# A change to a kernel

A Trainium2 kernel in raw Bass. Each change is traced through the code before it is run; then its result is given, and at the end why.

## The inputs

From the reference program:

~~~python
kernel_name = 'mk_gnn_preln_d1_gnn_r8_08bc4e'
_drawn_inputs = setup_inputs
def setup_inputs(seed: int=0):
    np.random.seed(seed)
    _w = jnp.asarray
    def _rec_inputs():
        import jax
        import jax.numpy as jnp
        _gk = jax.random.key(seed)
        x = -0.0003713 + 1 * jax.random.normal(jax.random.fold_in(_gk, 1), (12500, 128), jnp.float32)
        _s = jax.random.randint(jax.random.fold_in(_gk, 2), (200000,), 0, 12500, jnp.int32)
        _d = jax.random.randint(jax.random.fold_in(_gk, 3), (200000,), 0, 12500, jnp.int32)
        _loop = jnp.arange(12500, dtype=jnp.int32)
        src = jnp.concatenate([_s, _d, _loop])
        dst = jnp.concatenate([_d, _s, _loop])
        _o = jnp.argsort(dst, stable=True)
        src = src[_o]
        dst = dst[_o]
        edge_attr_48 = -4.21973e-05 + 0.999841 * jax.random.normal(jax.random.fold_in(_gk, 12), (412500, 48), jnp.float32)
        return (x, src, dst, edge_attr_48)
    x, src, dst, edge_attr_48 = _rec_inputs()
    def _L0_gnn_setup():
        import jax, jax.numpy as jnp
        import numpy as np
        N_NODES = 12500
        N_EDGES = 200000
        NODE_DIM = 128
        EDGE_DIM = 48
        GLOBAL_DIM = 64
        N_GRAPHS = 64
        HIDDEN = 256
        key = jax.random.key(seed)
        ks = jax.random.split(key, 9)
        nodes = jax.random.normal(ks[0], (N_NODES, NODE_DIM), dtype=jnp.float32)
        edges = jax.random.normal(ks[1], (N_EDGES, EDGE_DIM), dtype=jnp.float32)
        edge_index = jax.random.randint(ks[2], (2, N_EDGES), 0, N_NODES, dtype=jnp.int64)
        batch = jnp.sort(jax.random.randint(ks[3], (N_NODES,), 0, N_GRAPHS, dtype=jnp.int64))
        graph_globals = jax.random.normal(ks[4], (N_GRAPHS, GLOBAL_DIM), dtype=jnp.float32)
        in_dim = NODE_DIM + EDGE_DIM + GLOBAL_DIM
        s1 = 1.0 / np.sqrt(in_dim)
        s2 = 1.0 / np.sqrt(HIDDEN)
        W1 = jax.random.uniform(ks[5], (in_dim, HIDDEN), minval=-s1, maxval=s1, dtype=jnp.float32)
        b1 = jax.random.uniform(ks[6], (HIDDEN,), minval=-s1, maxval=s1, dtype=jnp.float32)
        W2 = jax.random.uniform(ks[7], (HIDDEN, NODE_DIM), minval=-s2, maxval=s2, dtype=jnp.float32)
        b2 = jax.random.uniform(ks[8], (NODE_DIM,), minval=-s2, maxval=s2, dtype=jnp.float32)
        return {'nodes': nodes, 'edges': edges, 'edge_index': edge_index, 'batch': batch, 'graph_globals': graph_globals, 'W1': W1, 'b1': b1, 'W2': W2, 'b2': b2}
    _L0_gnn_all = _L0_gnn_setup()
    _L0_gnn_in = {k: v for k, v in _L0_gnn_all.items() if k in ('graph_globals', 'W1', 'b1', 'W2', 'b2')}
    del _L0_gnn_all
    return {'x': x, 'src': src, 'dst': dst, 'edge_attr_48': edge_attr_48, 'L0_gnn_graph_globals': _L0_gnn_in['graph_globals'], 'L0_gnn_W1': _L0_gnn_in['W1'], 'L0_gnn_b1': _L0_gnn_in['b1'], 'L0_gnn_W2': _L0_gnn_in['W2'], 'L0_gnn_b2': _L0_gnn_in['b2']}
def setup_inputs(seed=0):
    import zlib
    import numpy as np
    out = dict(_drawn_inputs(seed))
    spreads = {}
    factors = {'L0_gnn_b1': 4.149}
    for name, (base, spread) in spreads.items():
        noise = np.random.default_rng([zlib.crc32(name.encode()), seed]).standard_normal(out[name].shape)
        drawn = base * np.exp(spread * noise) if base else spread * noise
        out[name] = jnp.asarray(drawn.astype(out[name].dtype))
    for name, factor in factors.items():
        out[name] = (out[name] * factor).astype(out[name].dtype)
    return out
~~~

## The kernel

This version passes the check below. Parts that the changes do not touch are left out, as marked.

~~~python
import concourse.bass as bass
from concourse import mybir
from contextlib import ExitStack
P = 128
EDGES_PER_ROW = 7
WINDOW = 32
F_NODE, F_EDGE, F_GLOBAL, HIDDEN = 128, 48, 64, 256
QUADS = ((0, 4), (4, 4), (8, 4), (12, 4), (16, 3))
QUAD_WINDOW = ((0, 128), (96, 240), (200, 352), (0, 128), (96, 216))
PART_QUADS = ((0, 1, 2), (3, 4))
PART_GROUP = (0, 12)
PART_WINDOW = (352, 216)
PLACE_WIDTH = (38, 32)
GROUPS = 19
NQ = len(QUADS)
LAST_QUADS = ((0, 4), (4, 1))
LAST_GROUPS = 5
TILE = 512
NJ = TILE // P
STACK, STACK_LOW = 112, 64
EPS = 1e-5
class At:
    def __init__(self, c, i=0):
        self.c, self.i = c, i
        self.static = isinstance(i, int)
        self.value = c + 2 * i if self.static else i * 2 + c
        self.parity = c % 2
        self.third = self.value % 3 if self.static else 0
        self.value_is_last = False
    def plus(self, n):
        return At(self.c + n, self.i)
    @property
    def turn(self):
        return self.i + self.c // 2
    def below(self, n):
        return self.static and self.value < n
class Again:
    def __init__(self, tiles, m):
        self.m, self.static, self.parity, self.third = m, False, 0, 0
        self.value = m + tiles
        self.value_is_last = isinstance(m, int)
    def below(self, n):
        return False
def gnn_kernel(nc, x, dst, edges, graph_globals, w1, b1, w2, b2, out):
    fp32, fp32r, i32 = mybir.dt.float32, mybir.dt.float32r, mybir.dt.int32
    ALU = mybir.AluOpType
    ACT = mybir.ActivationFunctionType
    AX = mybir.AxisListType
    nodes, n_edges = x.shape[0], edges.shape[0]
    group_edges = P * EDGES_PER_ROW
    step_edges = group_edges * GROUPS
    full_steps = n_edges // step_edges
    steps = full_steps + 1
    tiles = -(-nodes // TILE)
    last_edge0 = n_edges - LAST_GROUPS * group_edges
    repeated = full_steps * step_edges - last_edge0
    last_width = 2 * P
    last_node0 = nodes - last_width
# ... lines 59 to 62 left out
    ROW = EDGES_PER_ROW * F_EDGE
    STEP_COLS = GROUPS * EDGES_PER_ROW
    n_groups = full_steps * GROUPS + LAST_GROUPS
    first_last = n_groups - LAST_GROUPS
    blocks = -(-n_groups // P)
# ... lines 68 to 70 left out
    n_bases = 2 * steps
    all_adds = 2 * full_steps + 1
    ctx = ExitStack()
    with ctx:
        def sb(name, shape, dt=fp32):
            return ctx.enter_context(nc.sbuf_tensor(name, shape, dt))
        def bank(name):
            return ctx.enter_context(nc.psum_tensor(name, [P, 512], fp32))
        def sem(name):
            return ctx.enter_context(nc.semaphore(name))
# ... lines 81 to 203 left out
        out_ready = sem("out_ready")
        xb_ready = sem("xb_ready")
        out_copied = sem("out_copied")
        out_added = sem("out_added")
# ... lines 208 to 210 left out
        w1_split = sem("w1_split")
        tile_high_ready = sem("tile_high_ready")
        tile_low_ready = sem("tile_low_ready")
        worst_ready = sem("worst_ready")
        worst_shared = sem("worst_shared")
# ... lines 216 to 224 left out
        def last_tile():
            k = At(tiles - 1)
            k.value_is_last = True
            return k
        def quads_of(s):
            return LAST_QUADS if s.static and s.value == steps - 1 else QUADS
        def part_quads(s, h):
            if s.static and s.value == steps - 1:
                return PART_QUADS[0][:len(LAST_QUADS)] if h == 0 else ()
            return PART_QUADS[h]
        def tile_node0(k):
            if k.value_is_last:
                return last_node0
            return (k.m if isinstance(k, Again) else k.value) * TILE
        def tile_strip(k):
            return (k.m if isinstance(k, Again) else k.value) * P
        def strips_of(k):
            return last_width // P if k.value_is_last else NJ
        def agg_tile(k):
            if k.value_is_last:
                return agg[:, :, last_node0 // NJ:nodes // NJ].rearrange("f (b j) a -> f j a b", b=2)
            return agg[:, :, bass.ds(tile_strip(k), P)]
        def sums_tile(k, row):
            sums = tile_sums[k.parity][row:row + F_EDGE, 0:strips_of(k) * P]
            if k.value_is_last:
                return sums.rearrange("f (j a b) -> f j a b", b=2, j=2)
            return sums.rearrange("f (j p) -> f j p", j=NJ)
        def moments_before(k):
            return k.value * NJ - (NJ - last_width // P if isinstance(k, Again) else 0)
        def x_landed(k):
            if isinstance(k, Again):
                return x_in[0], (k.m + (tiles + 1) // 2) * 16 + 16
            return x_in[k.parity], k.turn * 16 + 16
        def general_tiles(eng, body):
            with eng.Fori(0, tiles - 1) as m:
                body(Again(tiles, m))
            body(Again(tiles, tiles - 1))
# ... lines 262 to 264 left out
        def _(sp):
# ... lines 266 to 283 left out
            def load_quad(s, q):
                g0, ng = quads_of(s)[q]
                if not s.below(2):
                    sp.wait_ge(edges_used, s.plus(-2).value * NQ + q + 1)
                e0 = last_edge0 if s.static and s.value == steps - 1 else s.value * step_edges
                src = edge_view[bass.ds((e0 + g0 * group_edges) * F_EDGE, ng * group_edges * F_EDGE)]
                sp.dma_start(edge_buf[s.parity][:, g0:g0 + ng, :],
                             src.rearrange("(g p d) -> p g d", g=ng, p=P)).then_inc(edges_in[s.parity][q], 16)
            def load_part(s, h):
                for q in part_quads(s, h):
                    load_quad(s, q)
            def load_x(k):
                if isinstance(k, Again):
                    sp.wait_ge(normed, k.value)
                    sp.wait_ge(xb_ready, k.value)
                elif not k.below(2):
                    sp.wait_ge(normed, k.value - 1)
                    sp.wait_ge(xb_ready, k.value - 1)
                nj = strips_of(k)
                sp.dma_start(x_buf[k.parity][:, 0:nj, :], x[bass.ds(tile_node0(k), nj * P), :]
                             .rearrange("(p j) f -> p j f", j=nj)).then_inc(x_in[k.parity], 16)
            def store(k):
                sp.wait_ge(out_added, k.value + 1)
                sp.dma_start(out[bass.ds(tile_node0(k), TILE), :].rearrange("(p j) f -> p j f", j=NJ),
                             out_buf[k.parity][:, :, :]).then_inc(stored[k.parity], 16)
            def store_second(k):
                whole = second_rows // 16 * 16
                for r0, r1 in ((0, whole), (whole, second_rows)):
                    sp.dma_start(out[tile_node0(k) + NJ * r0:tile_node0(k) + NJ * r1, :]
                                 .rearrange("(p j) f -> p j f", j=NJ),
                                 out_buf[k.parity][r0:r1, :, :]).then_inc(stored[k.parity], 16)
            def store_last(k, signal):
                sp.dma_start(out[last_node0:, :].rearrange("(p j) f -> p j f", j=last_width // P),
                             out_buf[k.parity][:, 0:last_width // P, :]).then_inc(signal, 16)
            def load_weights():
                sp.wait_ge(stacks_zeroed, 1)
                for row in (0, STACK_LOW):
                    sp.dma_start(w1_edge[row:row + F_EDGE, :], w1[F_NODE:F_NODE + F_EDGE, :])\
                        .then_inc(weights_in, 16)
                sp.dma_start(w1_node[:, :], w1[0:F_NODE, :]).then_inc(weights_in, 16)
                sp.dma_start(w2_sb[:, :, :], w2.rearrange("(c p) n -> p c n", p=P)).then_inc(weights_in, 16)
            def load_bias():
                sp.dma_start(b2_rows[:, :], bass.AP(tensor=b2.tensor, offset=0, ap=[[0, P], [1, F_NODE]]))\
                    .then_inc(b2_in, 16)
                sp.dma_start(w1_global[:, :], w1[F_NODE + F_EDGE:, :]).then_inc(bias_in, 16)
                sp.dma_start(global_col[:, :], graph_globals[0:1, :].rearrange("a g -> g a")).then_inc(bias_in, 16)
                sp.dma_start(b1_col[:, :], b1.rearrange("(c p) -> p c", p=P)).then_inc(bias_in, 16)
# ... lines 331 to 347 left out
                if s + 2 < steps:
                    load_part(At(s + 2), 1)
                if 1 <= s + 1 < blocks:
                    load_dst(s + 1)
            for k in range(steps - 4, tiles - 2):
                store(At(k))
            sp.wait_ge(last_added, 1)
            store_second(At(tiles - 2))
            sp.wait_ge(last_added, 2)
            store_last(last_tile(), last_stored)
            sp.wait_ge(stored[0], 16 * (tiles // 2))
            sp.wait_ge(stored[1], 16 * (tiles // 2) + 16)
            sp.wait_ge(last_stored, 16)
            sp.wait_ge(flag_ready, 1)
            flag = sp.value_load(general_flag[0:1, 0:1], min_val=0, max_val=1)
            with sp.If(flag > 0):
                def load_chunk(n, group0, edge0, ng):
                    sp.wait_ge(general_used, group0 + 1)
                    src = edge_view[bass.ds(edge0 * F_EDGE, ng * group_edges * F_EDGE)]
                    sp.dma_start(edge_buf[0][:, 0:ng, :], src.rearrange("(g p d) -> p g d", g=ng, p=P))\
                      .then_inc(general_edges_in, 16)
                    sp.dma_start(general_dst[:, 0:ng, :], dst[bass.ds(edge0, ng * group_edges)]
                                 .rearrange("(g p r) -> p g r", g=ng, p=P)).then_inc(general_dst_in, 16)
                with sp.Fori(0, tiles) as b:
                    with sp.Fori(0, full_steps) as c:
                        load_chunk(b * steps + c, b * n_groups + c * GROUPS, c * step_edges, GROUPS)
                    load_chunk(b * steps + full_steps, b * n_groups + first_last, last_edge0, LAST_GROUPS)
                def tile(k):
                    load_x(k)
                    if k.value_is_last:
                        sp.wait_ge(out_added, k.value + 1)
                        store_last(k, stored[0])
                    else:
                        store(k)
                general_tiles(sp, tile)
                sp.wait_ge(stored[0], 16 * (tiles // 2 + tiles))
        @block.gpsimd
        def _(pool):
            chain = [0]
            def link(ins):
                chain[0] += 1
                ins.then_inc(places_chain, 1)
                pool.wait_ge(places_chain, chain[0])
            def places():
                pool.wait_ge(consts_ready, 2 * NQ + 8)
                link(pool.tensor_copy(first_rel[:, 0:GROUPS], low_limit[:, :]))
                pool.wait_ge(base_ready, 2)
                link(pool.tensor_copy(base_f[:, :], base_i[:, :]))
                for h, (g0, g1) in enumerate(((0, PART_GROUP[1]), (PART_GROUP[1], GROUPS))):
                    link(pool.tensor_scalar(first_rel[:, g0:g1], ends_i[:, g0:g1, 0], base_f[:, h:h + 1], None,
                                            ALU.subtract))
                link(pool.tensor_tensor(place_rel[:, 0:GROUPS], first_rel[:, 0:GROUPS], low_limit[:, :], ALU.subtract))
                padded = place_rel[:, :].unsqueeze(2).to_broadcast([steps, 4 * NQ, WINDOW])
                steps_ramp = ramp[0:steps, :].unsqueeze(1).to_broadcast([steps, 4 * NQ, WINDOW])
                pool.tensor_tensor(spread[:, :, :, :].rearrange("s q j w -> s (q j) w"), padded, steps_ramp,
                                   ALU.add).then_inc(spread_ready, 1)
            pool.memset(ones[:, :], 1.0).then_inc(ident_ready, 1)
            pool.wait_ge(ident_ready, 1)
            pool.affine_select(out=ident[:, :], in_=ones[:, :], compare_op=ALU.is_equal, fill=0.0,
                               base=0, pattern=[[-1, P]], channel_multiplier=1).then_inc(ident_ready, 1)
            pool.memset(ends_i[:, :, :], 0).then_inc(ends_zeroed, 1)
            pool.memset(eps_col[:, :], EPS).then_inc(eps_ready, 1)
            pool.iota(ramp[:, :], [[1, WINDOW]], base=0, channel_multiplier=0,
                      allow_small_or_imprecise_dtypes=True).then_inc(consts_ready, 1)
            pool.iota(node_ramp[:, :, :], [[1, NJ], [NJ, P]], base=0, channel_multiplier=0,
                      allow_small_or_imprecise_dtypes=True).then_inc(consts_ready, 1)
            pool.memset(place_rel[:, GROUPS:], 0.0).then_inc(consts_ready, 1)
            pool.iota(final_node[:, 0:PART_GROUP[1]], [[0, PART_GROUP[1]]], base=-TILE, channel_multiplier=TILE,
                      allow_small_or_imprecise_dtypes=True).then_inc(consts_ready, 1)
            pool.iota(final_node[:, PART_GROUP[1]:], [[0, GROUPS - PART_GROUP[1]]], base=0, channel_multiplier=TILE,
                      allow_small_or_imprecise_dtypes=True).then_inc(consts_ready, 1)
            pool.iota(base_floor[:, :].rearrange("o (s h) -> o s h", h=2), [[TILE, steps], [TILE, 2]], base=-TILE,
                      channel_multiplier=0, allow_small_or_imprecise_dtypes=True).then_inc(consts_ready, 1)
            pool.affine_select(out=group_live[:, :], in_=ones[0:steps, 0:GROUPS], compare_op=ALU.is_ge, fill=0.0,
                               base=n_groups - 1, pattern=[[-1, GROUPS]], channel_multiplier=-GROUPS)\
                .then_inc(consts_ready, 1)
            for (g0, ng), (low, high) in zip(QUADS, QUAD_WINDOW):
                pool.memset(low_limit[:, g0:g0 + ng], float(low)).then_inc(consts_ready, 1)
                pool.memset(high_limit[:, g0:g0 + ng], float(high - 1)).then_inc(consts_ready, 1)
            pool.memset(violation[:, :], 0.0).then_inc(consts_ready, 1)
            pool.dma_start(step_base_i[0:1, 0:2 * full_steps], bass.AP(
                tensor=dst.tensor, offset=0,
                ap=[[1, 1], [step_edges, full_steps], [PART_GROUP[1] * group_edges, 2]])).then_inc(bases_in, 16)
            for n in range(2):
                pool.dma_start(step_base_i[0:1, 2 * full_steps + n:2 * full_steps + n + 1], bass.AP(
                    tensor=dst.tensor, offset=last_edge0, ap=[[1, 1], [1, 1]])).then_inc(bases_in, 16)
            pool.memset(zeros[:, :], 0.0).then_inc(zeros_ready, 1)
            pool.memset(w1_edge[:, :], 0.0).then_inc(stacks_zeroed, 1)
            for p in range(2):
                pool.memset(tile_sums[p][:, :].bitcast(fp32), 0.0).then_inc(stacks_zeroed, 1)
            places()
            for j in (0, 1):
                pool.memset(agg[:, j, :], 0.0).then_inc(agg_zeroed, 1)
            def x_plus_b2(k):
                if k.below(1):
                    pool.wait_ge(b2_in, 16)
                pool.wait_ge(*x_landed(k))
                if isinstance(k, Again):
                    pool.wait_ge(out_added, k.value)
                elif not k.below(3):
                    pool.wait_ge(out_added, k.value - 2)
                nj = strips_of(k)
                pool.tensor_tensor(xb_buf[k.third][:, 0:nj, :], x_buf[k.parity][:, 0:nj, :],
                                   b2_rows[:, :].unsqueeze(1).to_broadcast([P, nj, F_NODE]),
                                   ALU.add).then_inc(xb_ready, 1)
            def add_out(k):
                pool.wait_ge(out_copied, k.value + 3)
                pool.wait_ge(xb_ready, k.value + 1)
                if isinstance(k, Again):
                    pool.wait_ge(stored[0], (k.m + tiles // 2) * 16)
                elif not k.below(2):
                    pool.wait_ge(stored[k.parity], k.turn * 16)
                nj = strips_of(k)
                pool.tensor_tensor(out_buf[k.parity][:, 0:nj, :], mlp_out[:, 0:nj, :], xb_buf[k.third][:, 0:nj, :],
                                   ALU.add).then_inc(out_added, 1)
            for s in range(steps):
                if s >= 3:
                    add_out(At(s - 3))
                x_plus_b2(last_tile() if s == tiles - 1 else At(s))
            add_out(At(tiles - 3))
            pool.wait_ge(flag_ready, 1)
            flag = pool.value_load(general_flag[0:1, 0:1], min_val=0, max_val=1)
            with pool.If(flag > 0):
                def tile(k):
                    x_plus_b2(k)
                    add_out(k)
                general_tiles(pool, tile)
        @block.scalar
        def _(act):
            def relative(b):
                rows = min(P, n_groups - b * P)
                act.wait_ge(dst_in[b], 16 * ((b * P < first_last) + 3 * (b == blocks - 1)))
                act.wait_ge(rel_turned, 2 * b)
                act.activation(neg_first[0:rows, b:b + 1], dst_rows[0:rows, b, 0:1], ACT.Copy, scale=-1.0)\
                   .then_inc(neg_first_ready, 1)
                act.wait_ge(neg_first_ready, b)
                act.activation(rel_rows[0:rows, :], dst_rows[0:rows, b, 0:group_edges], ACT.Identity,
                               bias=neg_first[0:rows, b:b + 1]).then_inc(rel_rows_ready, 1)
            def copy_rel(b):
                rows = min(P, n_groups - b * P)
                for h, (r0, r1) in enumerate(halves[:1] if b == 0 else halves):
                    act.wait_ge(rel_turned, 2 * b + h + 1)
                    dest = rel[:, b * P * EDGES_PER_ROW:(b * P + rows) * EDGES_PER_ROW]\
                        .rearrange("p (g r) -> p r g", r=EDGES_PER_ROW)[:, r0:r1, :]
                    act.activation(dest, hidden_bank[h][:, 0:(r1 - r0) * P]
                                   .rearrange("p (r g) -> p r g", g=P)[:, :, 0:rows], ACT.Copy)\
                        .then_inc(rel_ready, 2 * steps if (b, h) == (blocks - 1, 1) else 1)
            def copy_sums(s, h):
                quads = part_quads(s, h)
                act.wait_ge(edges_used, s.value * NQ + quads[-1] + 1)
                if s.value > 0:
                    act.wait_ge(window_ready[h], s.value)
                n = len(quads)
                if s.value == 0 and h == 1:
                    act.wait_ge(rest_zeroed, 1)
                act.activation(sums_high[h][:, 0:n, :],
                               group_bank[h][:, 0:n * F_EDGE].rearrange("p (q f) -> p q f", f=F_EDGE),
                               ACT.Copy).then_inc(sums_copied[h], 1)
            def deviate(k):
                nj = strips_of(k)
                act.wait_ge(moments_ready, moments_before(k) + nj)
                act.activation(deviation[:, 0:nj], mean_var[:, 0:nj, 1], ACT.Sqrt, bias=eps_col[:, :])\
                    .then_inc(deviation_ready, 1)
            def normalise(k):
                act.wait_ge(shift_ready, k.value + 1)
                if not k.below(1):
                    act.wait_ge(x_turned, k.value)
                for j in range(strips_of(k)):
                    done = act.activation(normed_x[:, j, :], x_buf[k.parity][:, j, :], ACT.Relu,
                                          bias=shift[:, j:j + 1], scale=inverse[:, j:j + 1])
                done.then_inc(normed, 1)
            def copy_turned(k, from_bank=turned_bank):
                act.wait_ge(x_turned, k.value + 1)
                if isinstance(k, Again):
                    act.wait_ge(hidden_ready, k.value * 2)
                elif not k.below(2):
                    act.wait_ge(hidden_ready, 2 * k.value - 2)
                cols = strips_of(k) * P
                act.activation(normed_t[k.parity][:, 0:cols], from_bank[:, 0:cols], ACT.Copy)\
                   .then_inc(turned_copied, 1)
            def tile_high(k):
                if isinstance(k, Again):
                    act.wait_ge(general_added, 2 * tiles + 1)
                    act.wait_ge(hidden_ready, k.value * 2)
                else:
                    act.wait_ge(agg_added, min(2 * k.value + 3, all_adds) + 3)
                    if not k.below(2):
                        act.wait_ge(hidden_ready, 2 * k.value - 2)
                act.activation(sums_tile(k, 0), agg_tile(k), ACT.Copy).then_inc(tile_high_ready, 1)
            def relu_hidden(k):
                if isinstance(k, Again):
                    act.wait_ge(out_ready, k.value)
                elif not k.below(2):
                    act.wait_ge(out_ready, k.value - 1)
                for c in range(2):
                    act.wait_ge(hidden_ready, k.value * 2 + c + 1)
                    cols = strips_of(k) * P
                    act.activation(hidden[k.parity][:, c, 0:cols], hidden_bank[c][:, 0:cols], ACT.Relu,
                                   bias=hidden_bias[:, c:c + 1]).then_inc(hidden_copied, 1)
            def copy_out(k):
                act.wait_ge(out_ready, k.value + 1)
                if not k.below(1):
                    act.wait_ge(out_added, k.value)
                cols = strips_of(k) * P
                act.activation(mlp_out[:, :, :].rearrange("p j f -> p (j f)")[:, 0:cols], out_bank[:, 0:cols],
                               ACT.Copy).then_inc(out_copied, 1)
            def load_ends(n):
                act.dma_start(ends_i[0:full_steps, :, n:n + 1], bass.AP(
                    tensor=dst.tensor, offset=n * (group_edges - 1),
                    ap=[[step_edges, full_steps], [group_edges, GROUPS], [1, 1]])).then_inc(tables_in[n], 16)
                act.dma_start(ends_i[full_steps:, 0:LAST_GROUPS, n:n + 1], bass.AP(
                    tensor=dst.tensor, offset=last_edge0 + n * (group_edges - 1),
                    ap=[[1, 1], [group_edges, LAST_GROUPS], [1, 1]])).then_inc(tables_in[n], 16)
            act.wait_ge(ends_zeroed, 1)
            load_ends(0)
            act.wait_ge(eps_ready, 1)
            act.activation(deviation[:, 0:1], eps_col[:, :], ACT.Sqrt).then_inc(setup_scalar, 1)
            act.wait_ge(setup_scalar, 1)
            copy_rel(0)
            def zero_strip(j):
                act.wait_ge(zeros_ready, 1)
                act.activation(agg[:, j, :], zeros[:, 0:1].to_broadcast([F_EDGE, strip]), ACT.Copy)\
                   .then_inc(agg_zeroed, 1)
            def split_weights():
                act.wait_ge(weights_in, 4 * 16)
                act.wait_ge(stacks_zeroed, 3)
                act.activation(w1_high[:, :], w1_edge[:, :], ACT.Copy).then_inc(w1_high_ready, 1)
            def bias():
                act.wait_ge(bias_summed, 1)
                for c in range(2):
                    act.activation(hidden_bias[:, c:c + 1], hidden_bank[c][:, 0:1], ACT.Identity,
                                   bias=b1_col[:, c:c + 1]).then_inc(bias_ready, 1)
                act.wait_ge(bias_ready, 2)
# ... lines 581 to 595 left out
            tile_high(At(0))
            for s in range(2, full_steps):
                if s >= 3:
                    copy_out(At(s - 3))
# ... lines 600 to 630 left out
                def tile(k):
                    deviate(k)
                    normalise(k)
                    copy_turned(k)
                    tile_high(k)
                    relu_hidden(k)
                    copy_out(k)
                general_tiles(act, tile)
        @block.vector
        def _(dve):
            chain = [0]
            def link(ins):
                chain[0] += 1
                ins.then_inc(setup_chain, 1)
                dve.wait_ge(setup_chain, chain[0])
            def first_relative():
                dve.wait_ge(dst_in[0], 16)
                dve.tensor_scalar(rel_rows[:, :], dst_rows[:, 0, 0:group_edges], dst_rows[:, 0, 0:1], None,
                                  ALU.subtract).then_inc(rel_rows_ready, 1)
                r0, r1 = halves[1]
                dve.wait_ge(rel_turned, 2)
                dve.tensor_copy(rel[:, 0:P * EDGES_PER_ROW].rearrange("p (g r) -> p r g", r=EDGES_PER_ROW)[:, r0:r1, :],
                                hidden_bank[1][:, 0:(r1 - r0) * P].rearrange("p (r g) -> p r g", g=P))\
                   .then_inc(rel_ready, 1)
            def check_sorted(b):
                rows = min(P, n_groups - b * P)
                link(dve.tensor_tensor_reduce(
                    out=rel_rows[0:rows, :], in0=dst_rows[0:rows, b, 0:group_edges],
                    in1=dst_rows[0:rows, b, 1:], scale=1.0, scalar=-1.0, op0=ALU.subtract, op1=ALU.max,
                    accum_out=violation[0:rows, b:b + 1]))
            def part_bases():
                dve.wait_ge(tables_in[0], 2 * 16)
                for h in range(2):
                    dve.tensor_scalar(base_i[:, h:h + 1], ends_i[:, PART_GROUP[h]:PART_GROUP[h] + 1, 0], -NJ, None,
                                      ALU.bitwise_and).then_inc(base_ready, 1)
            def step_bases():
                dve.wait_ge(bases_in, 3 * 16)
                link(dve.tensor_tensor(step_base_f[:, :], step_base_i[:, :], base_floor[:, :], ALU.max))
                link(dve.tensor_scalar(step_base[:, :], step_base_f[:, :], 0.0, float(nodes - 1), ALU.max, ALU.min))
                link(dve.tensor_scalar(step_base4[:, :], step_base[:, :], 2, None, ALU.arith_shift_right))
            def check_windows():
# ... lines 672 to 674 left out
                for h, (g0, g1) in enumerate(((0, PART_GROUP[1]), (PART_GROUP[1], GROUPS))):
                    link(dve.tensor_scalar(last_rel[:, g0:g1], last_f[:, g0:g1], base_f[:, h:h + 1], None,
                                           ALU.subtract))
                link(dve.tensor_tensor(tests[:, 0, :], last_rel[:, :], first_rel[:, 0:GROUPS], ALU.subtract))
                link(dve.tensor_scalar(tests[:, 0, :], tests[:, 0, :], float(1 - WINDOW), None, ALU.add))
                link(dve.tensor_tensor(tests[:, 1, :], low_limit[:, :], first_rel[:, 0:GROUPS], ALU.subtract))
                link(dve.tensor_tensor(tests[:, 2, :], last_rel[:, :], high_limit[:, :], ALU.subtract))
                link(dve.tensor_tensor(tests[:, 3, :], final_node[:, :], first_f[:, :], ALU.subtract))
                link(dve.tensor_scalar(tests[:, 4, :], last_f[:, :], float(1 - nodes), None, ALU.add))
                link(dve.tensor_scalar(tests[:, 5, :], first_f[:, :], -1.0, None, ALU.mult))
# ... lines 685 to 689 left out
            def make_onehot(s, q):
                if s.value >= steps or q >= len(quads_of(s)):
                    return
                g0, ng = quads_of(s)[q]
                if s.value > 0:
                    dve.wait_ge(edges_used, (s.value - 1) * NQ + q + 1)
                cols, c0 = ng * EDGES_PER_ROW, g0 * EDGES_PER_ROW
                r0 = s.value * STEP_COLS + c0
                dve.tensor_tensor(
                    onehot[:, c0:c0 + cols, :],
                    rel[:, r0:r0 + cols].unsqueeze(2).to_broadcast([P, cols, WINDOW]),
                    ramp_const.unsqueeze(1).to_broadcast([P, cols, WINDOW]),
                    ALU.is_equal).then_inc(onehot_ready, 1)
            def make_placing(s, h):
                if s.value == 0:
                    dve.wait_ge(position_ready, 1)
                else:
                    dve.wait_ge(window_ready[h], s.value)
                q0, nq, width = PART_QUADS[h][0], len(part_quads(s, h)), PLACE_WIDTH[h]
                dve.tensor_tensor(placing[h][:, 0:nq, :, 0:width],
                                  node_ramp[:, :, 0:width].unsqueeze(1).to_broadcast([P, nq, NJ, width]),
                                  position_const[:, q0:q0 + nq, s.value:s.value + 1].unsqueeze(3)
                                  .to_broadcast([P, nq, NJ, width]),
                                  ALU.is_equal).then_inc(placing_ready[h], 1)
            def add_window(s, h):
                width = PART_WINDOW[h] // NJ
                n = 2 * s.value + h
                base = dve.value_load(step_base4[0:1, n:n + 1], min_val=0, max_val=(nodes - 1) // NJ)
                place = agg[:, :, bass.ds(base, width)]
                dve.wait_ge(window_ready[h], s.value + 1)
                if n > 0:
                    dve.wait_ge(agg_added, n + 3)
                dve.tensor_tensor(place, place, window_bank[h][0:F_EDGE, :]
                                  .rearrange("f (j i) -> f j i", j=NJ)[:, :, 0:width], ALU.add)\
                    .then_inc(agg_added, 1)
            def low_sums(s, h):
                n = len(part_quads(s, h))
                dve.wait_ge(sums_copied[h], s.value + 1)
                dve.tensor_tensor(sums_low[h][:, 0:n, :],
                                  group_bank[h][:, 0:n * F_EDGE].rearrange("p (q f) -> p q f", f=F_EDGE),
                                  sums_high[h][:, 0:n, :].bitcast(fp32), ALU.subtract).then_inc(sums_split[h], 1)
            def moments(k):
                dve.wait_ge(*x_landed(k))
                if not k.below(1):
                    dve.wait_ge(shift_ready, k.value)
                for j in range(strips_of(k)):
                    dve.bn_stats(bn6[:, j, :], x_buf[k.parity][:, j, :]).then_inc(moments_halfway, 1)
            def join_moments(k):
                if k.static:
                    dve.wait_ge(moments_halfway, moments_before(k) + strips_of(k))
                for j in range(strips_of(k)):
                    dve.bn_aggr(mean_var[:, j, :], bn6[:, j, :]).then_inc(moments_ready, 1)
            def invert(k):
                dve.wait_ge(deviation_ready, k.value + 1)
                if not k.below(1):
                    dve.wait_ge(normed, k.value)
                nj = strips_of(k)
                dve.reciprocal(inverse[:, 0:nj], deviation[:, 0:nj]).then_inc(inverse_ready, 1)
                dve.wait_ge(inverse_ready, k.value + 1)
                dve.scalar_tensor_tensor(out=shift[:, 0:nj], in0=mean_var[:, 0:nj, 0], scalar=-1.0,
                                         in1=inverse[:, 0:nj],
                                         op0=ALU.mult, op1=ALU.mult).then_inc(shift_ready, 1)
            def tile_low(k):
                dve.wait_ge(tile_high_ready, k.value + 1)
                dve.tensor_tensor(sums_tile(k, STACK_LOW), agg_tile(k), sums_tile(k, 0).bitcast(fp32), ALU.subtract)\
                   .then_inc(tile_low_ready, 1)
            def last_out(k, bank, n):
                nj = strips_of(k)
                dve.wait_ge(out_ready, n)
                dve.wait_ge(xb_ready, n)
                dve.wait_ge(stored[k.parity], k.turn * 16)
                dve.tensor_tensor(out_buf[k.parity][:, 0:nj, :],
                                  bank[:, 0:nj * P].rearrange("p (j f) -> p j f", j=nj),
                                  xb_buf[k.third][:, 0:nj, :], ALU.add).then_inc(last_added, 1)
            for h in range(2):
                dve.sem_inc(sums_split[h], 1)
            dve.sem_inc(agg_added, 3)
            dve.sem_inc(tile_low_ready, 2)
            dve.wait_ge(consts_ready, 2 * NQ + 8)
            dve.tensor_copy(ramp_const, ramp[:, :]).then_inc(ramp_ready, 1)
            dve.memset(group_bank[1][QUADS[-1][1] * WINDOW:, F_EDGE:2 * F_EDGE], 0.0).then_inc(rest_zeroed, 1)
            first_relative()
            dve.wait_ge(ramp_ready, 1)
            dve.wait_ge(rel_ready, 2)
            for q in PART_QUADS[0]:
                make_onehot(At(0), q)
            part_bases()
            for q in PART_QUADS[1]:
                make_onehot(At(0), q)
            for q in PART_QUADS[0]:
                make_onehot(At(1), q)
            step_bases()
            dve.wait_ge(position_turned, 1)
            dve.tensor_copy(position_const.rearrange("p q s -> p (q s)"), out_bank[:, 0:NQ * steps])\
               .then_inc(position_ready, 1)
            make_placing(At(0), 0)
            make_placing(At(0), 1)
            low_sums(At(0), 0)
            low_sums(At(0), 1)
            moments(At(0))
            join_moments(At(0))
            for q in PART_QUADS[1]:
                make_onehot(At(1), q)
            invert(At(0))
            moments(At(1))
            join_moments(At(1))
            make_onehot(At(2), 0)
            make_onehot(At(2), 1)
            dve.wait_ge(agg_zeroed, 4)
            add_window(At(0), 0)
            add_window(At(0), 1)
            make_placing(At(1), 0)
            make_placing(At(1), 1)
            low_sums(At(1), 0)
            low_sums(At(1), 1)
            for q in (2, 3, 4):
                make_onehot(At(2), q)
            for s in range(1, full_steps):
                n = At(s + 1)
                if s >= 2:
                    if n.value * GROUPS % P + GROUPS > P:
                        dve.wait_ge(rel_ready, 2 * (n.value * GROUPS // P + 2))
                    make_onehot(n, 0)
                    if s == 2:
                        dve.wait_ge(w1_high_ready, 1)
                        dve.tensor_tensor(w1_low[:, :], w1_edge[:, :], w1_high[:, :].bitcast(fp32), ALU.subtract)\
                           .then_inc(w1_split, 1)
                    tile_low(At(s - 2))
                    make_onehot(n, 1)
                    low_sums(At(s), 0)
                    make_onehot(n, 2)
                    low_sums(At(s), 1)
                    make_onehot(n, 3)
                    make_onehot(n, 4)
                invert(At(s))
                add_window(At(s), 0)
                add_window(At(s), 1)
                make_placing(n, 0)
                if s + 1 < full_steps:
                    make_placing(n, 1)
                k = last_tile() if s + 1 == tiles - 1 else n
                moments(k)
                join_moments(k)
                if s == 2 * blocks + 2:
                    dve.wait_ge(rel_ready, 2 * blocks)
                    c0 = first_last * EDGES_PER_ROW
                    link(dve.memset(rel[0:masked_rows, c0:c0 + EDGES_PER_ROW], -1.0))
                    link(dve.memset(rel[0:masked_rows + 1, c0:c0 + masked_rest], -1.0))
            second, last = At(tiles - 2), last_tile()
            invert(last)
            tile_low(At(tiles - 3))
            low_sums(At(steps - 1), 0)
            add_window(At(steps - 1), 0)
            tile_low(second)
            tile_low(last)
            for b in range(blocks):
                check_sorted(b)
            check_windows()
            last_out(second, out_bank, tiles - 1)
            last_out(last, group_bank[0], tiles)
            dve.wait_ge(worst_shared, 1)
            dve.tensor_reduce(worst_all[0:1, :], group_bank[1][0:1, 0:P], AX.X, ALU.max).then_inc(setup_chain, 1)
            dve.wait_ge(setup_chain, chain[0] + 1)
            dve.tensor_scalar(general_flag[:, :], worst_all[0:1, :], 0.0, None, ALU.is_gt).then_inc(flag_ready, 1)
            dve.wait_ge(flag_ready, 1)
            flag = dve.value_load(general_flag[0:1, 0:1], min_val=0, max_val=1)
            with dve.If(flag > 0):
                dve.sem_inc(general_staged, 1)
                dve.sem_inc(general_added, 1)
                dve.wait_ge(stored[0], 16 * (tiles // 2))
                dve.wait_ge(stored[1], 16 * (tiles // 2) + 16)
                dve.wait_ge(last_stored, 16)
                dve.sem_inc(out_copied, 2)
                dve.sem_inc(out_added, 2)
                def chunk(b, n, group0, ng):
                    cols = ng * EDGES_PER_ROW
                    dve.wait_ge(general_dst_in, n * 16 + 16)
                    dve.wait_ge(general_staged, group0 * 2 + 1)
                    dve.tensor_copy(general_rel[:, 0:cols], general_dst[:, 0:ng, :].rearrange("p g r -> p (g r)"))\
                        .then_inc(general_rel_chain, 1)
                    dve.wait_ge(general_rel_chain, n * 3 + 1)
                    if ng == LAST_GROUPS:
                        dve.memset(general_rel[0:masked_rows, 0:EDGES_PER_ROW], -1.0).then_inc(general_rel_chain, 1)
                        dve.wait_ge(general_rel_chain, n * 3 + 2)
                        dve.memset(general_rel[0:masked_rows + 1, 0:masked_rest], -1.0)\
                            .then_inc(general_rel_chain, 1)
                    else:
                        dve.sem_inc(general_rel_chain, 2)
                    with dve.Fori(0, ng) as g:
                        dve.wait_ge(general_edges_in, n * 16 + 16)
                        dve.wait_ge(general_used, group0 + g + 1)
                        dve.tensor_copy(general_edges, edge_buf[0][:, :, :].rearrange("p g d -> p (g d)")
                                        [:, bass.ds(g * ROW, ROW)]).then_inc(general_staged, 1)
                        dve.wait_ge(general_rel_chain, n * 3 + 3)
                        dve.wait_ge(general_added, 2 * b + 1)
                        dve.tensor_tensor(
                            general_onehot,
                            general_rel[:, bass.ds(g * EDGES_PER_ROW, EDGES_PER_ROW)].unsqueeze(2)
                            .to_broadcast([P, EDGES_PER_ROW, TILE]),
                            node_ramp[:, :, :].rearrange("p j i -> p (j i)").unsqueeze(1)
                            .to_broadcast([P, EDGES_PER_ROW, TILE]),
                            ALU.is_equal).then_inc(general_staged, 1)
                with dve.Fori(0, tiles) as b:
                    with dve.Fori(0, full_steps) as c:
                        chunk(b, b * steps + c, b * n_groups + c * GROUPS, GROUPS)
                    chunk(b, b * steps + full_steps, b * n_groups + first_last, LAST_GROUPS)
                    dve.wait_ge(general_summed, b + 1)
                    dve.tensor_copy(agg[:, :, bass.ds(b * P, P)],
                                    window_bank[0][0:F_EDGE, :].rearrange("f (j i) -> f j i", j=NJ))\
                        .then_inc(general_added, 1)
                    dve.wait_ge(general_added, 2 * b + 2)
                    dve.tensor_scalar(node_ramp[:, :, :], node_ramp[:, :, :], float(TILE), None,
                                      ALU.add).then_inc(general_added, 1)
                def tile(k):
                    moments(k)
                    dve.wait_ge(moments_halfway, moments_before(k) + strips_of(k))
                    dve.tensor_copy(general_rel[:, 0:1], eps_col[:, :])
                    join_moments(k)
                    invert(k)
                    tile_low(k)
                general_tiles(dve, tile)
        @block.tensor
        def _(pe):
            def turn_rel(b):
                pe.wait_ge(rel_rows_ready, b + 1)
                if not isinstance(b, int):
                    pe.wait_ge(hidden_copied, b * 4 + 6)
                for h, (r0, r1) in enumerate(halves):
                    for r in range(r0, r1):
                        done = pe.transpose(
                            hidden_bank[h][:, (r - r0) * P:(r - r0 + 1) * P],
                            rel_rows[:, :].rearrange("g (p r) -> g r p", r=EDGES_PER_ROW)[:, r, :], ident[:, :])
                    done.then_inc(rel_turned, 1)
            def sum_quad(s, q):
                g0, ng = quads_of(s)[q]
                h = 0 if q in PART_QUADS[0] else 1
                n = q - PART_QUADS[h][0]
                p = s.parity
                pe.wait_ge(edges_in[p][q], s.turn * 16 + 16)
                pe.wait_ge(onehot_ready, s.value * NQ + q + 1)
                if n == 0:
                    pe.wait_ge(sums_split[h], s.value + 1)
                for r in range(EDGES_PER_ROW):
                    for j in range(ng):
                        done = pe.matmul(
                            group_bank[h][WINDOW * j:WINDOW * (j + 1), n * F_EDGE:(n + 1) * F_EDGE],
                            onehot[:, (g0 + j) * EDGES_PER_ROW + r, :],
                            edge_buf[p][:, g0 + j, r * F_EDGE:(r + 1) * F_EDGE],
                            start=(r == 0), stop=(r == EDGES_PER_ROW - 1))
                done.then_inc(edges_used, 1)
            def sum_part(s, h, clock=0):
                for q in part_quads(s, h):
                    sum_quad(s, q)
                    keep_clock(clock, window_bank[0])
            def place(s, h):
                quads = part_quads(s, h)
                pe.wait_ge(sums_split[h], s.value + 2)
                pe.wait_ge(placing_ready[h], s.value + 1)
                if not s.below(1):
                    pe.wait_ge(agg_added, s.value * 2 + h + 2)
                bank = window_bank[h][0:F_EDGE, :].rearrange("f (j i) -> f j i", j=NJ)
                for n, q in enumerate(quads):
                    low, high = QUAD_WINDOW[q]
                    rows = quads_of(s)[q][1] * WINDOW
                    for part, sums in enumerate((sums_high, sums_low)):
                        done = pe.matmul(bank[:, :, low // NJ:high // NJ], sums[h][0:rows, n, :],
# ... lines 956 to 959 left out
            def turn_x(k, to_bank=turned_bank):
                pe.wait_ge(normed, k.value + 1)
                if to_bank is not turned_bank:
                    pe.wait_ge(sums_split[1], full_steps + 1)
                elif isinstance(k, Again):
                    pe.wait_ge(out_copied, k.value + 2)
# ... lines 966 to 972 left out
            def first_layer(k):
# ... lines 974 to 977 left out
                for c in range(2):
# ... lines 979 to 981 left out
                    if c == 0:
                        pe.wait_ge(tile_low_ready, k.value + 3)
                    pe.matmul(hidden_bank[c][:, 0:cols], w1_high[:, c * P:(c + 1) * P], tile_sums[k.parity][:, 0:cols],
                              start=False, stop=False)
                    pe.matmul(hidden_bank[c][:, 0:cols], w1_low[:, c * P:(c + 1) * P], tile_sums[k.parity][:, 0:cols],
                              start=False, stop=True).then_inc(hidden_ready, 1)
            def second_layer(k, to_bank=out_bank):
                pe.wait_ge(hidden_copied, k.value * 2 + 8)
                if to_bank is out_bank:
                    pe.wait_ge(out_copied, k.value + 2)
                    if not isinstance(k, Again):
                        pe.wait_ge(turned_copied, k.plus(2).value + 1)
                for j in range(strips_of(k)):
                    for c in range(2):
                        done = pe.matmul(to_bank[:, j * P:(j + 1) * P], hidden[k.parity][:, c, j * P:(j + 1) * P],
                                         w2_sb[:, c, :], start=(c == 0), stop=(c == 1))
                done.then_inc(out_ready, 1)
            def turn_places():
                pe.wait_ge(spread_ready, 1)
                for q in range(NQ):
                    done = pe.transpose(out_bank[:, q * steps:(q + 1) * steps],
                                        spread[:, q, :, :].rearrange("s j w -> s (j w)"), ident[0:steps, 0:steps])
                done.then_inc(position_turned, 1)
            def sum_bias():
                pe.wait_ge(bias_in, 3 * 16)
                pe.wait_ge(rel_ready, 2)
                for c in range(2):
                    done = pe.matmul(hidden_bank[c][:, 0:1], w1_global[:, c * P:(c + 1) * P], global_col[:, :],
                                     start=True, stop=True)
                done.then_inc(bias_summed, 1)
            def keep_clock(n, bank):
                ones16 = ones[:, :].bitcast(mybir.dt.bfloat16)
                for _ in range(n):
                    pe.matmul(bank[:, 0:2 * P], ones16[:, 0:P], ones16[:, :], start=True, stop=True)
            def share_worst():
                pe.wait_ge(worst_ready, 1)
                pe.wait_ge(turned_copied, tiles + 1)
                pe.transpose(group_bank[1][0:1, 0:P], worst[:, :], ident[:, :]).then_inc(worst_shared, 1)
# ... lines 1020 to 1023 left out
            def layers_and_places(s):
                turn_x(s.plus(-1))
                first_layer(s.plus(-2))
                place(s, 0)
                place(s, 1)
                second_layer(s.plus(-2))
            with pe.Fori(0, full_steps // 2) as i:
                even, odd = At(0, i), At(1, i)
                sum_part(even, 0)
# ... lines 1033 to 1067 left out
            with pe.If(flag > 0):
# ... lines 1069 to 1071 left out
                def chunk(group0, ng):
                    with pe.Fori(0, ng) as g:
                        n = group0 + g
                        pe.wait_ge(general_staged, n * 2 + 3)
                        for r in range(EDGES_PER_ROW):
                            done = pe.matmul(bank_g, general_edges[:, r * F_EDGE:(r + 1) * F_EDGE],
                                             general_onehot[:, r, :], start=False, stop=False)
                        done.then_inc(general_used, 1)
                with pe.Fori(0, tiles) as b:
                    pe.wait_ge(general_added, b * 2 + 1)
                    pe.matmul(bank_g, zeros[0:1, 0:F_EDGE], zeros[0:1, :], start=True, stop=False)
                    with pe.Fori(0, full_steps) as c:
                        chunk(b * n_groups + c * GROUPS, GROUPS)
                    chunk(b * n_groups + first_last, LAST_GROUPS)
                    pe.matmul(bank_g, zeros[0:1, 0:F_EDGE], zeros[0:1, :], start=False, stop=True)\
                        .then_inc(general_summed, 1)
                def tile(k):
                    turn_x(k)
                    first_layer(k)
                    second_layer(k)
                general_tiles(pe, tile)
_INS = ["x", "dst", "edge_attr_48", "L0_gnn_graph_globals", "L0_gnn_W1", "L0_gnn_b1", "L0_gnn_W2", "L0_gnn_b2"]
def kernel(**inputs):
# ... lines 1095 to 1100 left out
    for name in _INS:
        a = _np.ascontiguousarray(inputs[name])
        arrays[f"in_{name}"] = a
        args.append(nc.dram_tensor(f"in_{name}", a.shape, _mybir.dt.from_np(a.dtype), kind="ExternalInput").ap())
    shape = arrays["in_x"].shape
    args.append(nc.dram_tensor("out_0", shape, _mybir.dt.from_np(_np.dtype("float32")), kind="ExternalOutput").ap())
# ... lines 1107 to 1109 left out
~~~

## The check

Each version is built for the chip and then run in the instruction-level simulator with its race detector on. The run must end, and the outputs must be finite and agree with the reference within bounds. A version can fail by a data race, a semaphore race, a deadlock, NaN or inf, wrong values, a read of memory that it has not written, or a refusal by the build. The simulator fills memory that was never written with NaN and refuses most reads of bytes that still belong to an earlier tile. The race detector takes semaphore waits and drains, with what follows from them, as order. Queue order serves between TensorE's matmuls and transposes, except in the row-tile case below; on another engine it does not order a compute instruction's write after an earlier compute instruction's read, whatever the distance. It also counts as data races, when nothing orders them, two engines on one PSUM bank and 32-partition quadrant, reads included; two matmuls from different row tiles of one tiling mode into one bank and quadrant; and two Pool instructions in which different Q7 cores both read or both write the same 16 partitions, the cores being counted from each operand's start partition. A wait on an engine's compute instruction covers its earlier compute instructions. Most reads of SBUF or PSUM bytes last written under another tensor's name are refused, padding included.

## Change 1, to the kernel above

~~~diff
--- before.py
+++ after.py
@@ -460,7 +460,13 @@
                 nj = strips_of(k)
                 pool.tensor_tensor(out_buf[k.parity][:, 0:nj, :], mlp_out[:, 0:nj, :], xb_buf[k.third][:, 0:nj, :],
                                    ALU.add).then_inc(out_added, 1)
+            def tile_low(k):
+                pool.wait_ge(tile_high_ready, k.value + 1)
+                pool.tensor_tensor(sums_tile(k, STACK_LOW), agg_tile(k), sums_tile(k, 0).bitcast(fp32), ALU.subtract)\
+                    .then_inc(tile_low_ready, 1)
             for s in range(steps):
+                if 2 <= s < full_steps:
+                    tile_low(At(s - 2))
                 if s >= 3:
                     add_out(At(s - 3))
                 x_plus_b2(last_tile() if s == tiles - 1 else At(s))
@@ -814,7 +820,6 @@
                         dve.wait_ge(w1_high_ready, 1)
                         dve.tensor_tensor(w1_low[:, :], w1_edge[:, :], w1_high[:, :].bitcast(fp32), ALU.subtract)\
                            .then_inc(w1_split, 1)
-                    tile_low(At(s - 2))
                     make_onehot(n, 1)
                     low_sums(At(s), 0)
                     make_onehot(n, 2)
@@ -837,6 +842,7 @@
                     link(dve.memset(rel[0:masked_rows + 1, c0:c0 + masked_rest], -1.0))
             second, last = At(tiles - 2), last_tile()
             invert(last)
+            dve.wait_ge(tile_low_ready, tiles - 3 + 2)
             tile_low(At(tiles - 3))
             low_sums(At(steps - 1), 0)
             add_window(At(steps - 1), 0)
~~~

### Trace

1. Hunks in order.
- Hunk 1 adds a Pool `tile_low(k)`: waits on `tile_high_ready`, reads `agg` and rows 0..47 of `tile_sums[k.parity]`, writes rows 64..111 of it, increments `tile_low_ready`. It is called for s = 2..`full_steps`-1 ahead of `add_out`.
- Hunk 2 removes the VectorE `tile_low(At(s - 2))` from the step loop, along with its wait on `tile_high_ready`.
- Hunk 3 adds `dve.wait_ge(tile_low_ready, tiles - 3 + 2)` before the VectorE tail.

2. Numbers: `group_edges` = 896, `step_edges` = 17024, `full_steps` = 412500 // 17024 = 24, `steps` = 25, `tiles` = 25. Pool handles k = 0..21. VectorE keeps k = 22, 23, 24.

3. Do the counts on `tile_low_ready` stay unambiguous? `dve.sem_inc(tile_low_ready, 2)` is among the opening `sem_inc`s of the VectorE queue. Pool's first increment follows `tile_high(0)`, which waits for `agg_added` ≥ 6, raised by VectorE later. After k = 0 the value is 3, after k = 10 it is 13, after k = 21 it is 24. `first_layer` waits for `k.value + 3`, which matches. The new wait asks for 25 - 3 + 2 = 24, so VectorE's increments to 25, 26, 27 come after all of Pool's.

4. Is there a cycle? Pool's `tile_low(s-2)` needs `tile_high(s-2)`, which needs `agg_added` ≥ 2(s-2)+6 and `hidden_ready` ≥ 2(s-2)-2. The first comes from `add_window` of step s-1; the second needs `tile_low(s-4)`, earlier in the Pool queue. In the printed ScalarE loop, `copy_out(s-3)` waits for `out_added` ≥ s-3, which comes from Pool's trip s-1. Pool's `add_out(s-3)` and `x_plus_b2(s)` now sit behind `tile_low(s-2)`. The position of `tile_high` in the ScalarE loop (lines 600 to 630) and most of `first_layer` are left out. The printed lines show no cycle.

5. What did the removed wait carry for VectorE? `add_window(s)` writes `agg` near node 512·s and had followed `tile_high(s-2)`. The reads of tile s-2 cover strip columns (s-2)·128..(s-1)·128. The write starts at `step_base4`, which is clamped by `base_floor` = 512(s-1) for h = 0, so at column (s-1)·128 or later. For s = 2 the read takes columns 0..127 and the write starts at 128 or later; for s = 23 the read ends at 2815 and the write starts at 2816 or later. These ranges are disjoint.

6. Who orders Pool's accesses against other engines?
- Its read of `agg` and of rows 0..47 follows `tile_high_ready` ≥ k+1, which follows `agg_added` ≥ 2k+6.
- Its write of rows 64..111 overwrites what `first_layer(k-2)` read. `tile_high(k)` waits `hidden_ready` ≥ 2k-2, the end of tile k-2.
- `tile_high(k+2)` overwrites rows 0..47 after `hidden_ready` ≥ 2k+2, which follows `tile_low_ready` ≥ k+3.

All three are closed by semaphores.

7. Are the operands legal on Pool? `agg` and `tile_sums` take Pool memsets in the existing code, so they lie in SBUF. Both inputs start at partition 0 and the output at partition 64, with 48 channels. The output is written without `.bitcast(fp32)`, unlike the Pool memset, so its dtype is probably fp32r. On a Pool output of that dtype, and on an output start partition that differs from the inputs', the Trainium skill does not say whether the build refuses. A refusal is possible, but no printed line shows one.

8. Neighbours on Pool. The Trainium skill, "GPSIMD Engine Reference", warns that consecutive Pool instructions are no barrier between Q7 cores. The check counts cores from each operand's start partition.
- `tile_low` writes partitions 64..79, 80..95, 96..111 with cores 0, 1, 2.
- `add_out` writes `out_buf[...][:, 0:nj, :]` and `x_plus_b2` writes `xb_buf[...][:, 0:nj, :]`, both from partition 0 over 128 partitions, so partitions 64..79 are written by core 4.
- Reads all start at partition 0, so the cores agree there.

Different cores therefore write the same 16 partitions, and the rule as stated names partitions, not bytes. The question is whether a wait separates them.

9. Trip s = 2 runs `tile_low(0)`, then `x_plus_b2(2)`, with no `add_out`. That call waits only on `x_landed`: `x_in[0]` ≥ 32. `k.below(3)` skips the `out_added` wait. The load of x tile 2 waits `normed` ≥ 1 and `xb_ready` ≥ 1, and neither follows `tile_low(0)`. Nothing waits on `tile_low_ready` between the two Pool writes.

10. Trip s = 3 runs `tile_low(1)`, then `add_out(0)`, which waits `out_copied` ≥ 3 and `xb_ready` ≥ 1. `copy_out(0)` follows `second_layer(0)`, which covers `tile_low(0)` through `first_layer(0)` but not `tile_low(1)`. In `layers_and_places`, `first_layer(1)` comes a step later. Trips 12 and 23 have the same gap.

11. Weighing. The counts, the `agg` ranges and the cross-engine order hold. A build refusal would come first but rests on nothing printed. The unordered pair `tile_low(0)` and `x_plus_b2(2)` lacks a wait on every schedule and fits the check's rule on Q7 cores writing partitions 64..111. The forecast is a data race at trip s = 2.

Verdict before the run: it fails with a data race (chance of passing: 17 in 100).

### Result

The version failed with a data race.

~~~text
RaceCondition: Serialization hazard (Pool instruction with Q7 core 4 writing SBUF partitions 64-79 then Pool instruction with Q7 core 0 writing SBUF partitions 64-79): the earlier instruction is Pool instruction #44 and engine Pool is only synchronized with Pool instructions through #42 when the current instruction issues; two Q7 cores both reading, or both writing, the same 16 SBUF partitions at the same time can corrupt data and hang the Pool engine (seen on trn2 hardware). Make the Pool engine wait for the earlier instruction's completion before it issues the current one.
Earlier instruction:
I-559 :  PL TensorTensor wait:S[x_in1]>=16 out=[dt.float32@xb_buf1_set:[[512, 128], [1, 512]]] in=[dt.float32@x_buf1_set:[[512, 128], [1, 512]], dt.float32@b2_rows_set:[[128, 128], [0, 4], [1, 128]]] op=AluOpType.add  update:S[xb_ready]++1
Current instruction:
I-561 :  PL TensorTensor wait:S[tile_high_ready]>=1 out=[dt.float32r@tile_sums0_set+32768:[[512, 48], [1, 512]]] in=[dt.float32@agg_set:[[12864, 48], [3216, 4], [1, 128]], dt.float32@tile_sums0_set:[[512, 48], [1, 512]]] op=AluOpType.subtract  update:S[tile_low_ready]++1
~~~

## Trying a fix

Step 8 names this rule. The message catches the entry side: #44, `x_plus_b2(1)` (`xb_buf1_set`, core 4), against `tile_low(0)` (`tile_sums0_set`, core 0), partitions 64-79. Both sides need a completion wait: `xb_ready` ≥ `k.value + 2` before, `tile_low_ready` ≥ `k.value + 3` after.

~~~diff
--- before.py
+++ after.py
@@ -463,6 +463,8 @@
             def tile_low(k):
                 pool.wait_ge(tile_high_ready, k.value + 1)
+                pool.wait_ge(xb_ready, k.value + 2)
                 pool.tensor_tensor(sums_tile(k, STACK_LOW), agg_tile(k), sums_tile(k, 0).bitcast(fp32), ALU.subtract)\
                     .then_inc(tile_low_ready, 1)
+                pool.wait_ge(tile_low_ready, k.value + 3)
             for s in range(steps):
                 if 2 <= s < full_steps:
~~~

Before `tile_low(s - 2)`, s calls of `x_plus_b2` are done, and the `xb_ready` wait covers every earlier Pool compute instruction. Afterwards `tile_low_ready` is 2 plus `k.value + 1`, so the second wait is exact and nothing later in the queue overlaps. Both waits look backwards and add no cycle. The left-out lines of `first_layer` are the risk: if `w1_low` was ordered only by the old VectorE increment, a race would show. `w1_split` makes that unlikely. Chance of passing: 80 in 100.

The patched version passed the check.

The pass confirms that the two waits order all 22 Pool `tile_low` calls against the Pool instructions on both sides, and the check found no second fault behind on the path that ran. It does not prove either wait alone, and the patched version was not run on a chip. The forecast's remark on `w1_low` rested on left-out lines; the pass bears out the order. Given up is the overlap of Q7 cores around each call; the change itself stays.

## Why change 1 failed

Deciding rule, from the check and the message: two Pool instructions in which different Q7 cores write the same 16 partitions need a completion wait or an explicit drain between them; the cores are counted from each operand's start partition. Before the change, the loop's Pool writes, `x_plus_b2` and `add_out`, both started at partition 0, so their cores agreed without a wait.

The message reports corruption and hangs seen on trn2; this kernel was not run on a chip.

The trace in hindsight. Step 8 decided it. Steps 9 and 10 then tested only the instruction after each `tile_low`, so the forecast of a data race at trip s = 2 holds, but the reported pair is the one before: `x_plus_b2(1)`, then `tile_low(0)`. The trace's pair is unordered too by the printed lines, though no run tested it alone. The counts of steps 2 and 3 recount correctly. The patched version's pass settles step 7, since the build accepted the float32r Pool output starting at partition 64, and step 4, which rested partly on left-out lines: the simulator ran to the end without a deadlock.

To carry over. When an instruction moved to Pool has an operand whose start partition differs from those of the other Pool instructions, work out which Q7 core touches each 16 partitions. Where different cores both write, or both read, the same 16 partitions, look for a completion wait between the two instructions. Do so against the Pool instructions before it and after it, not only against its direct neighbours.
